# A change to a kernel

A Trainium2 kernel in raw Bass. Each change is traced through the code before it is run; then its result is given, and at the end why.

## The inputs

From the reference program:

~~~python
kernel_name = 'mk_xattn_ffn_d2_seqx_r8_a2c2e6'
~~~

The reference program's inputs, by name, type and shape:

~~~text
x: float32 [4, 256, 128]
ctx_1024: float32 [4, 256, 128]
mask_BxSxS2_ik1: int32 [4, 256, 256]
L0_xattn_wq: float32 [128, 128]
L0_xattn_bq: float32 [128]
L0_xattn_wk: float32 [128, 128]
L0_xattn_bk: float32 [128]
L0_xattn_wv: float32 [128, 128]
L0_xattn_bv: float32 [128]
L0_xattn_wo: float32 [128, 128]
L0_xattn_bo: float32 [128]
L0_xattn_pos_bias: float32 [256, 256]
L0_xattn_gamma: float32 [128]
L0_xattn_beta: float32 [128]
L0_xattn_w1: float32 [128, 512]
L0_xattn_b1: float32 [512]
L0_xattn_w2: float32 [512, 128]
L0_xattn_b2: float32 [128]
L0_ffn_w_gate: float32 [512, 128]
L0_ffn_w_up: float32 [512, 128]
L0_ffn_w_down: float32 [128, 512]
L1_xattn_Wq: float32 [128, 128]
L1_xattn_bq: float32 [128]
L1_xattn_Wk: float32 [128, 128]
L1_xattn_bk: float32 [128]
L1_xattn_Wv: float32 [128, 128]
L1_xattn_bv: float32 [128]
L1_xattn_Wo: float32 [128, 128]
L1_xattn_bo: float32 [128]
L1_ffn_w_red: float32 [128, 16]
L1_ffn_wg: float32 [8, 16]
L1_ffn_W1: float32 [8, 128, 256]
L1_ffn_b1: float32 [8, 256]
L1_ffn_W2: float32 [8, 256, 128]
L1_ffn_b2: float32 [8, 128]
~~~

## The kernel

This version passes the check below. Parts that the changes do not touch are left out, as marked.

~~~python
from contextlib import ExitStack
import concourse.bass as bass
import numpy as np
from concourse import mybir
F32, F16, BF16 = mybir.dt.float32, mybir.dt.float16, mybir.dt.bfloat16
I32, U32 = mybir.dt.int32, mybir.dt.uint32
ACT = mybir.ActivationFunctionType
ALU = mybir.AluOpType
AX = mybir.AxisListType
P = 128
B, T, D = 4, 256, 128
TILES = T // P
WINDOW = 32
HID = 512
HC = HID // P
NH, DK = 16, 8
PRING = 8
KRING = 4
QUADS = NH // 4
NE, EH, NG = 8, 256, 16
EC = EH // P
EPS = 1e-5
MAGIC = 12582912.0
BIG = 61440.0
# ... lines 25 to 31 stand in the diff
SEG = {}
NW = 0
for _name, _n in SEGS:
# ... lines 35 to 38 left out
NB = 0
for _name, _n in BSEGS:
    BSEG[_name] = (NB, NB + _n)
# ... lines 42 to 48 stand in the diff
    CSEG[_name] = (NC_, NC_ + _n)
    NC_ += _n
LN_IN, LN_A, LN_OUT, LN_FFN, LN_ATT, LN_MOE = range(6)
# ... lines 52 to 68 left out
POOL_ROOTS = (7, 11)
def tail_place(n, k):
    return divmod(4 * n + k - TAIL_START, 4 * QUADS)
def tail_at(n, k):
    b, place = tail_place(n, k)
    return (b, TAIL_STEPS.index(place)) if 0 <= b < B - 1 and place in TAIL_STEPS else None
SIGNALS = """
l_x0 l_x1 l_x2 l_x3 l_ctx l_cst l_pos l_gb l_bias l_mbias l_ctxT l_mask l_ffw l_out l_qkv l_wo l_w1 l_w2 l_wk
l_wv l_wq l_wo1 l_m1 l_m2 ones_ready rows_zero id_ready bias_hi bias_ready bias_neg bias_rest mbias_hi mbias_ready zeros_ready w_hi w_lo
w_lo_pool absum means_ready meanc ffscale ffw_r ffw_c ffw_ready kscale pos_masked pos_max ew_done ewT_mm ewT_hi
ewT_ready wgsq router_ready mask_ind count_mm colmask resmask flagsum flag_ready ctxT_hi
# ... lines 80 to 87 stand in the diff
    scope = ExitStack()
    with scope:
        def sb(name, shape, dt=F32):
            return scope.enter_context(nc.sbuf_tensor(name, shape, dt))
        sig = {n: scope.enter_context(nc.semaphore(n)) for n in SIGNALS}
        ps = scope.enter_context(nc.psum_tensor("ps", [P, 8, 512], F32))
        x_in = sb("x_in", [P, B, TILES, D])
        ctx_in = sb("ctx_in", [P, B, TILES, D])
        cst = sb("cst", [P, NC_])
# ... lines 97 to 103 stand in the diff
        w16 = sb("w16", [P, 2, NW], F16)
        ffw16 = sb("ffw16", [P, 3, HID], F16)
        ident = cst[:, CSEG["ident"][0]:CSEG["ident"][1]]
        id16 = sb("id16", [P, P], F16)
        idbig = sb("idbig", [P, P], BF16)
        ones32 = sb("ones32", [P, P])
        ones16 = sb("ones16", [P, T], F16)
# ... lines 111 to 113 left out
        halfs = sb("halfs", [P, 2 * NE])
        roots = sb("roots", [P, NE])
        minus_ones = sb("minus_ones", [P, NE])
        def c(name, rows=P):
            a, b_ = CSEG[name]
            return cst[0:rows, a:b_]
# ... lines 120 to 122 left out
        def w(name, part):
            a, b_ = SEG[name]
            return w16[:, part, a:b_]
# ... lines 126 to 131 left out
        gate_pt = sb("gate_pt", [P, 12 * TILES * T])
        hid_xm = sb("hid_xm", [P, 2 * B * HC * T], F16)
        eb_oT = sb("eb_oT", [P, B * QUADS * T])
        half_b = sb("half_b", [P, B * QUADS * T], F16)
        half_c = sb("half_c", [P, B * QUADS * T], F16)
        def taken(buf, start, n, rows=P):
            return buf[0:rows, start:start + n]
        at = 0
        bias_in = taken(gate_pt, 0, NB, 2)
        at += NB
        bias_h = taken(gate_pt, at, NB // 2, 2).bitcast(F16)
        at += NB // 2
        mbias_in = taken(gate_pt, at, EH + D, 2 * NE)
        at += EH + D
        mbias_h = taken(gate_pt, at, (EH + D) // 2, 2 * NE).bitcast(F16)
        at += (EH + D) // 2
        junk = taken(gate_pt, at, HID)
        at += HID
# ... lines 150 to 156 stand in the diff
        posmax = sb("posmax", [P, TILES])
        ewT = sb("ewT", [P, 2, TILES, T], F16)
        wgsq = sb("wgsq", [NG, NE])
        wnorm = sb("wnorm", [P, 5, NE])
        router = sb("router", [P, NE])
        logits = sb("logits", [P, B, TILES, NE])
        router16 = sb("router16", [P, 2, NE], F16)
# ... lines 164 to 170 stand in the diff
        rstd = sb("rstd", [P, NLN, B, TILES])
        nmean = sb("nmean", [P, NLN, B, TILES])
        nmr = sb("nmr", [P, NLN, B, TILES])
        rows = sb("rows", [P, B, TILES, D])
        emb = sb("emb", [P, B, TILES, D])
        colsA = sb("colsA", [P, 2, B, T], F16)
# ... lines 177 to 179 left out
        colsY = y_mem[:, :].bitcast(F16).rearrange("p (a b n) -> p a b n", a=2, b=B)
        ctxT = colsY
        n_mem = sb("n_mem", [P, 2 * B * T])
        colsN = n_mem[:, 0:B * T].bitcast(F16).rearrange("p (a b n) -> p a b n", a=2, b=B)
# ... lines 184 to 187 left out
        half = B * TILES * 2 * D
        eb = eb_oT[:, 0:half].rearrange("p (b t n) -> p b t n", b=B, t=TILES)
        oT = eb_oT[:, :].rearrange("p (b q n) -> p b q n", b=B, q=QUADS)
        ffw_in = eb_oT[:, half:half + 3 * HID].rearrange("p (k n) -> p k n", k=3)
        g = gate_pt[:, 0:B * TILES * HID].rearrange("p (b t n) -> p b t n", b=B, t=TILES)
        silu = gate_pt[:, B * TILES * HID:].rearrange("p (b n) -> p b n", b=B)
        pt = taken(gate_pt, 0, PRING * TILES * T).rearrange("p (k t n) -> p k t n", k=PRING, t=TILES)
        hid16 = hid_xm[:, :].rearrange("p (a b c n) -> p a b c n", a=2, b=B, c=HC)
        va = hid_xm[:, :].bitcast(F32).rearrange("p (b t h k) -> p b t h k", b=B, t=TILES, h=NH)
        eb16 = hid_xm[:, 0:2 * half].rearrange("p (a b t n) -> p a b t n", a=2, b=B, t=TILES)
        qh = eb_oT[:, 0:half].bitcast(F16).rearrange("p (b h n) -> p b h n", b=B, h=QUADS)
        resmask = wf[:, B * TILES * T:B * TILES * T + B * T].bitcast(BF16).rearrange("p (b t n) -> p b t n", b=B, t=TILES)
        gT = half_b[:, :].rearrange("p (b t c n) -> p b t c n", b=B, t=TILES, c=HC)
# ... lines 201 to 206 stand in the diff
        rden = sb("rden", [P, B, TILES, D])
        y = sb("y", [P, B, TILES, D])
        xb, x1, x2 = x_in, emb, y
        attn, y0, x3, nb, res = th, rden, xb, ctx_in, ctx_in
# ... lines 211 to 218 left out
        qT = qd_mem[:, :].bitcast(F16).rearrange("p (b n) -> p b n", b=B)
        kz = taken(gate_pt, PRING * TILES * T, KRING * 4 * T // 2).bitcast(F16).rearrange(
            "p (r h n) -> p r h n", r=KRING, h=4)
        mx = sb("mx", [P, B, NH, TILES])
        spread = sb("spread", [P, 2, TILES, P], F16)
        qb = sb("qb", [P, 2, T], F16)
        oden = sb("oden", [P, B, TILES, NH])
        top8 = sb("top8", [P, B, TILES, 8])
        topix = sb("topix", [P, B, TILES, 8], U32)
        ntop = sb("ntop", [P, B, TILES])
        onehot = sb("onehot", [P, B, TILES, 2 * NE], F16)
# ... lines 230 to 238 stand in the diff
            return ps[:, u % 2, :]
        def tail_bank(b):
            return ps[:, 7 if b < B - 1 else 6, :]
        def pair(b):
            return ps[:, 2 * b:2 * b + 2, :]
        block = scope.enter_context(nc.Block())
        @block.sync
        def _(sp):
            for b in range(B):
                sp.dma_start(x_in[:, b], x[b]).then_inc(sig[f"l_x{b}"], 16)
            sp.dma_start(cst[:, :], consts).then_inc(sig["l_cst"], 16)
# ... lines 250 to 265 left out
            sp.dma_start(wf32("m2"), weights[:, SEG["m2"][0]:SEG["m2"][1]]).then_inc(sig["l_m2"], 16)
            for b in range(B):
                sp.wait_ge(sig["y_out"], TILES * (b + 1))
                sp.dma_start(out[b], res[:, b]).then_inc(sig["l_out"], 16)
            sp.wait_ge(sig["l_out"], 16 * B)
        @block.gpsimd
        def _(pool):
# ... lines 273 to 280 left out
            def rstd_of(ln, b):
                pool.wait_ge(sig["ln_moments"], nth_norm(ln, b))
                if ln in NMR_TURN:
                    nc.gpsimd.tensor_scalar(nmean[:, ln, b, :], moments[:, ln, b, :, 0], -1.0, 0.0, ALU.mult, ALU.add)
                nc.gpsimd.tensor_scalar(vareps[:, ln, b, :], moments[:, ln, b, :, 1], EPS, 1.0, ALU.add,
                                        ALU.mult).then_inc(sig["ln_vareps"], 1)
                pool.wait_ge(sig["ln_vareps"], nth_norm(ln, b))
                nc.gpsimd.tensor_tensor(rstd[:, ln, b, :], vareps[:, ln, b, :], halfs[:, 0:TILES],
                                        ALU.pow).then_inc(sig["ln_rstd"], 1)
            def rows_shift(ln, b):
                pool.wait_ge(sig["ln_rstd"], nth_norm(ln, b))
# ... lines 292 to 301 left out
            for b in range(B):
                pool.wait_ge(sig["rows_ready"], nth(R_IN, b))
                nc.gpsimd.tensor_tensor(emb[:, b], rows[:, b], ctx_in[:, b], ALU.add).then_inc(sig["emb"], 1)
            pool.wait_ge(sig["l_pos"], 16)
            pool.wait_ge(sig["l_cst"], 16)
            nc.gpsimd.tensor_tensor(posw[:, :, :], posw[:, :, :], c("band").rearrange("p (a n) -> p a n", a=TILES),
                                    ALU.mult).then_inc(sig["pos_masked"], 1)
            nc.gpsimd.tensor_tensor(wgsq[:, :], c("wgT", NG), c("wgT", NG), ALU.mult).then_inc(sig["wgsq"], 1)
# ... lines 310 to 315 left out
            cols = slice(*BPARTS[1])
# ... lines 317 to 321 left out
            nc.gpsimd.tensor_tensor(bias16[0:2, cols], bias16[0:2, cols], bias_in[:, cols], ALU.add).then_inc(sig["bias_rest"], 1)
# ... lines 323 to 335 left out
            nc.gpsimd.tensor_scalar(router16[:, 0], router[:, :], 1.0, 0.0, ALU.mult, ALU.add).then_inc(sig["router_step"], 1)
# ... lines 337 to 351 left out
            nc.gpsimd.tensor_scalar(ffw16[:, :, :].rearrange("p k n -> p (k n)"), ffw_in[:, :, :].rearrange("p k n -> p (k n)"),
                                    -MAGIC, 1.0, ALU.add, ALU.mult).then_inc(sig["ffw_ready"], 1)
# ... lines 354 to 394 left out
            def separated_keys(n):
# ... lines 396 to 399 left out
                for k in range(4):
                    part = slice(32 * k, 32 * k + 32)
                    ins = nc.gpsimd.tensor_scalar(kz[part, n % KRING, k], ka[part, b, quad], 1.0, 0.0, ALU.mult, ALU.add)
                ins.then_inc(sig["kz_ready"], 1)
            pool.wait_ge(sig["kz_zero"], 1)
            pool.wait_ge(sig["ln_rstd"], nth_norm(LN_ATT, B - 1))
            for n in range(KRING):
                separated_keys(n)
            pool.wait_ge(sig["kz_ready"], KRING)
            shift_rows(0)
            shift_rows(1)
            for n in range(B * QUADS):
                if n in POOL_ROOTS:
                    rstd_of(LN_MOE, POOL_ROOTS.index(n))
                    rows_shift(LN_MOE, POOL_ROOTS.index(n))
                if n + 2 < B * QUADS:
                    shift_rows(n + 2)
                if n + KRING < B * QUADS:
                    pool.wait_ge(sig["spread"], n + 3)
                    separated_keys(n + KRING)
# ... lines 420 to 428 stand in the diff
            act.dma_start(ctx_in[:, :, :, :], ctx_rows).then_inc(sig["l_ctx"], 16)
            act.dma_start(gamma_b[:, :], gamma.partition_broadcast(P)).then_inc(sig["l_gb"], 16)
            act.dma_start(beta_b[:, :], beta.partition_broadcast(P)).then_inc(sig["l_gb"], 16)
            act.dma_start(bias_in[:, :], bias).then_inc(sig["l_bias"], 16)
            act.dma_start(mbias_in[:, :], mbias).then_inc(sig["l_mbias"], 16)
# ... lines 434 to 439 left out
            def bias_hi(k):
                cols = slice(*BPARTS[k])
                nc_act(bias_h[:, cols], bias_in[:, cols], ACT.Copy).then_inc(sig["bias_hi"], 1)
            bias_hi(0)
            for b in range(B):
                act.wait_ge(sig["turned"], nth(T_EMB, b))
                nc_act(colsA[:, 0, b], bank(b, 0)[:, 0:T], ACT.Copy).then_inc(sig["cols_hi"], 1)
# ... lines 447 to 467 left out
            nc_act(mbias_h[:, :], mbias_in[:, :], ACT.Copy).then_inc(sig["mbias_hi"], 1)
            for name in ("w1", "w2", "wk", "wv", "wq", "wo1"):
                split_hi(name)
            for b in range(B):
                act.wait_ge(sig["turned"], nth(T_Y, b))
                nc_act(colsY[:, 0, b], bank(b, 1)[:, 0:T], ACT.Copy).then_inc(sig["cols_hi"], 1)
# ... lines 474 to 479 left out
            for b in range(B):
                act.wait_ge(sig["turned"], nth(T_A, b))
                nc_act(a32[:, b], bank(b, 1)[:, 0:T], ACT.Identity, scale=gamma_col, bias=beta_col)
                nc_act(colsN[:, 0, b], bank(b, 1)[:, 0:T], ACT.Identity, scale=gamma_col, bias=beta_col)\
                    .then_inc(sig["cols_hi"], 1)
            act.wait_ge(sig["l_ctxT"], 16)
            nc_act(ctxT[:, 0], ctxT_in, ACT.Copy).then_inc(sig["ctxT_hi"], 1)
            for b in range(B):
                act.wait_ge(sig["hid_mm"], b + 1)
                nc_act(hid16[:, 0, b], pair(b), ACT.Relu).then_inc(sig["hid_hi"], 1)
# ... lines 490 to 492 left out
            for a in range(2):
                cols = slice(2 * a, 2 * a + 2)
# ... lines 495 to 524 left out
            for b in range(B):
                act.wait_ge(sig["turned"], nth(T_QUANT, b))
# ... lines 527 to 548 left out
            for b in range(B):
                act.wait_ge(sig["turned"], nth(T_QUERY, b))
                nc_act(colsA[:, 0, b], bank(b, 0)[:, 0:T], ACT.Copy).then_inc(sig["cols_hi"], 1)
# ... lines 552 to 555 left out
            def out_copy(m):
                act.wait_ge(sig["pv"], 2 * m + 2)
                b, half = divmod(m, 2)
# ... lines 559 to 562 left out
            def tail_act(b, step):
                tb = tail_bank(b)
                if step == 2:
                    act.wait_ge(sig["turned"], nth_of_tail(T_TAIL, b, False))
                    nc_act(colsY[:, 0, b], tb[:, 0:T], ACT.Copy).then_inc(sig["cols_hi"], 1)
                if step == 4:
                    act.wait_ge(sig["turned"], nth_of_tail(T_TAIL, b, True))
                    nc_act(colsN[:, 0, b], tb[:, 0:T], ACT.Copy).then_inc(sig["cols_hi"], 1)
                if step == 6:
                    act.wait_ge(sig["topix"], b + 1)
# ... lines 573 to 575 left out
                    ins.then_inc(sig["expsum"], 1)
                    act.wait_ge(sig["ohT_mm"], b + 1)
                    nc_act(ohT[0:2 * NE, b], tb[0:2 * NE, 0:T], ACT.Copy).then_inc(sig["ohT"], 1)
# ... lines 579 to 582 left out
                nc_act(qb[:, n % 2], ps[:, 6, 0:T], ACT.Copy).then_inc(sig["qb"], 1)
            shifted_query(0)
            def onehot_copy(b, half):
# ... lines 586 to 591 stand in the diff
                for k in range(4):
                    head = 4 * n + k
                    if k == 2 and n + 1 < B * QUADS:
                        shifted_query(n + 1)
                    act.wait_ge(sig["st_mm"], head + 1)
                    if head >= PRING:
                        act.wait_ge(sig["pv"], (head - PRING) // 4 + 1)
# ... lines 599 to 609 left out
            def gelu(b):
                act.wait_ge(sig["moe_h"], b + 1)
                nc_act(gelu32[:, b].rearrange("p c n -> p (c n)"), bank(b, 0), ACT.Gelu).then_inc(sig["gelu"], 1)
                act.wait_ge(sig["gelu"], b + 1)
                nc_act(gelu16[:, 0, b], gelu32[:, b], ACT.Copy).then_inc(sig["gelu_hi"], 1)
# ... lines 615 to 629 left out
        def _(dve):
# ... lines 631 to 635 left out
            def ln_moments(ln, b):
# ... lines 637 to 639 left out
                ins.then_inc(sig["ln_moments"], 1)
            def ln_rows(ln, b, src):
                dve.wait_ge(sig["ln_rstd"], nth_norm(ln, b))
# ... lines 643 to 654 left out
            V.memset(mbias16[:, :].bitcast(F32), 0.0).then_inc(sig["rows_zero"], 1)
            V.memset(ohT[:, :, :].rearrange("p b n -> p (b n)").bitcast(F32), 0.0).then_inc(sig["rows_zero"], 1)
# ... lines 657 to 665 left out
            V.tensor_copy(bias16[SEL_ROW:SEL_ROW + 1, BSEG["bk"][0]:BSEG["bk"][1]].rearrange("p (k n) -> p k n", k=QUADS),
                          c("sel")[SEL_ROW:SEL_ROW + 1].unsqueeze(1).to_broadcast([1, QUADS, P])).then_inc(sig["id_ready"], 1)
# ... lines 668 to 670 left out
            cols = slice(*BPARTS[0])
# ... lines 672 to 674 left out
            for b in range(B):
                dve.wait_ge(sig["cols_hi"], nth(C_EMB, b))
                lo_part(colsA[:, 1, b], bank(b, 0)[:, 0:T], colsA[:, 0, b], "cols_ready")
            dve.wait_ge(sig["pos_masked"], 1)
            V.tensor_reduce(posmax[:, :], posw[:, :, :], AX.X, ALU.max, negate=True).then_inc(sig["pos_max"], 1)
            for b in range(B):
# ... lines 681 to 684 left out
                V.tensor_reduce(kmx[:, b, 0:1], bank(b, 1)[:, T:2 * T], AX.X, ALU.max).then_inc(sig["kmax"], 1)
# ... lines 686 to 705 left out
            for b in range(B):
# ... lines 707 to 709 left out
                V.scalar_tensor_tensor(th[:, b], th[:, b], 1.0, nd[:, :, 0:D], ALU.add, ALU.mult)\
                    .then_inc(sig["ysig"], 1)
            for b in range(B):
                dve.wait_ge(sig["cols_hi"], nth(C_Y, b))
                lo_part(colsY[:, 1, b], bank(b, 1)[:, 0:T], colsY[:, 0, b], "cols_ready")
            for b in range(B):
                dve.wait_ge(sig["attn_mm"], b + 1)
                ln_stats(LN_A, b, lambda t: bank(b, 0)[:, t * D:(t + 1) * D])
                ln_moments(LN_A, b)
            for b in range(B):
                ln_rows(LN_A, b, lambda t: bank(b, 0)[:, t * D:(t + 1) * D])
            for b in range(B):
# ... lines 722 to 729 stand in the diff
            dve.wait_ge(sig["y"], B)
            dve.wait_ge(sig["l_mask"], 16)
            V.tensor_scalar(ind[:, :, :, :].rearrange("p a t n -> p (a t n)"), mask_in.rearrange("p a t n -> p (a t n)"),
                            0.0, None, ALU.is_equal).then_inc(sig["mask_ind"], 1)
            for b in range(B):
                dve.wait_ge(sig["hid_hi"], b + 1)
                V.scalar_tensor_tensor(hid16[:, 1, b].rearrange("p c n -> p (c n)"), pair(b).rearrange("p a n -> p (a n)"),
                                       0.0, hid16[:, 0, b].rearrange("p c n -> p (c n)"), ALU.max, ALU.subtract)\
                    .then_inc(sig["hid_ready"], 1)
            for first in range(0, B, 2):
                two = (first, first + 1)
                for b in two:
                    dve.wait_ge(sig["ff_mm"], b + 1)
                    ln_stats(LN_OUT, b, lambda t: bank(b, 0)[:, t * D:(t + 1) * D])
                    ln_moments(LN_OUT, b)
                for b in two:
                    dve.wait_ge(sig["xb"], b + 1)
                    dve.wait_ge(sig["ln_moments"], nth_norm(LN_OUT, b))
# ... lines 748 to 751 left out
                for b in two:
                    dve.wait_ge(sig["nb"], b + 1)
                    dve.wait_ge(sig["ln_rstd"], nth_norm(LN_OUT, b))
# ... lines 755 to 768 left out
            def quant_scale(b, row):
                dve.wait_ge(sig["amax"], B + 1 + GU_ORDER.index((b, 1)) if row else b + 1)
                V.tensor_scalar(amax[:, b, row, :], amax[:, b, row, :], 1e-5, 1.0 / 127.0, ALU.max, ALU.mult)\
                    .then_inc(sig["amaxc"], 1)
                dve.wait_ge(sig["amaxc"], nth(row // 2, b))
                V.reciprocal(amax[:, b, row + 1, :], amax[:, b, row, :]).then_inc(sig["ascale"], 1)
# ... lines 775 to 787 left out
            V.tensor_tensor(flag_f[:, 0:2], mask_sums[0:1, 0:2], mask_sums[0:1, 2:4], ALU.add).then_inc(sig["flagsum"], 1)
# ... lines 789 to 834 left out
            for b in range(B):
                if b > 1:
                    key_lo(b, 1)
                dve.wait_ge(sig["cols_hi"], nth(C_QUERY, b))
# ... lines 839 to 844 left out
            def head_max(n, i):
                b, quad = divmod(n, QUADS)
                t, pair_of = divmod(i, 2)
                head = 4 * quad + 2 * pair_of
                dve.wait_ge(sig["s_mm"], 4 * n + i + 1)
                V.tensor_reduce(mx[:, b, head:head + 2, t], score_bank(4 * n + i).rearrange("p (h n) -> p h n", h=2),
                                AX.X, ALU.max).then_inc(sig["smax"], 1)
# ... lines 852 to 860 left out
            def tail_dve(b, step):
                tb = tail_bank(b)
                if step < TILES:
                    heads = tb.rearrange("p (h r) -> p h r", h=NH)
                    dve.wait_ge(sig["oR_mm"], TILES * b + step + 1)
                    V.reciprocal(oden[:, b, step], heads[:, :, DK]).then_inc(sig["oden"], 1)
                    dve.wait_ge(sig["oden"], TILES * b + step + 1)
                    V.tensor_tensor(attn[:, b, step].rearrange("p (h k) -> p h k", h=NH), heads[:, :, 0:DK],
                                    oden[:, b, step].unsqueeze(2).to_broadcast([P, NH, DK]), ALU.mult)\
                        .then_inc(sig["attn"], 1)
                if step == 2:
                    dve.wait_ge(sig["cols_hi"], nth_of_tail(C_TAIL, b, False))
                    lo_part(colsY[:, 1, b], tb[:, 0:T], colsY[:, 0, b], "cols_ready")
                if step == 3:
                    dve.wait_ge(sig["wo1_mm"], b + 1)
                    V.tensor_tensor(x3[:, b].rearrange("p t n -> p (t n)"), tb[:, 0:T],
                                    x2[:, b].rearrange("p t n -> p (t n)"), ALU.add).then_inc(sig["x3"], 1)
                    dve.wait_ge(sig["x3"], b + 1)
                    ln_stats(LN_MOE, b, lambda t: x3[:, b, t])
                    ln_moments(LN_MOE, b)
                if step == 4:
                    dve.wait_ge(sig["cols_hi"], nth_of_tail(C_TAIL, b, True))
                    lo_part(colsN[:, 1, b], tb[:, 0:T], colsN[:, 0, b], "cols_ready")
                if step == 5:
                    dve.wait_ge(sig["logit_mm"], b + 1)
# ... lines 886 to 890 left out
                    ins.then_inc(sig["top8"], 1)
                    dve.wait_ge(sig["top8"], b + 1)
# ... lines 893 to 895 left out
                    ins.then_inc(sig["topix"], 1)
                    dve.wait_ge(sig["topix"], b + 1)
                    for t in range(TILES):
                        ins = V.tensor_scalar(onehot[:, b, t], c("iota"), topix[:, b, t, 0:1], None, ALU.is_equal)
                    ins.then_inc(sig["onehot"], 1)
            def masked_tokens(b):
                dve.wait_ge(sig["oh"], 2 * b + 2)
                if b >= 2:
                    dve.wait_ge(sig["moe_h"], b - 1)
                for part in range(2):
                    V.tensor_tensor(xm[b % 2][:, part], oh[:, b % 2],
                                    colsN[:, part, b].unsqueeze(1).to_broadcast([P, NE, T]), ALU.mult)\
                        .then_inc(sig["xm" if part else "xm_hi"], 1)
            for n in range(B * QUADS):
                for k in range(4):
                    if n + 2 < B * QUADS:
                        head_max(n + 2, k)
                    now, before = tail_at(n, k), tail_at(*divmod(4 * n + k - 1, 4))
# ... lines 914 to 917 left out
                    if (n, k) == (B * QUADS - 1, 0):
                        masked_tokens(0)
            def gates(b):
# ... lines 921 to 955 stand in the diff
            tail_dve(2, 5)
            tail_dve(3, 1)
            gates(0)
            gates(1)
# ... lines 960 to 979 stand in the diff
                return nc.tensor.matmul(dst, lhsT, rhs, start=start, stop=stop, skip_group_check=True)
            def product(dst, lhsT, rhs, start=True, stop=True):
                for n, (i, j) in enumerate(PASSES):
                    ins = mm(dst, lhsT(i), rhs(j), start and n == 0, stop and n == len(PASSES) - 1)
                return ins
            def transposed(dst, src):
                return nc.tensor.transpose(dst, src, ident)
            def row_bias(dst, name, stop=True):
                return mm(dst, ones16[:, 0:P], brow(name), False, stop)
            pe.wait_ge(sig["l_cst"], 16)
            for b in range(B):
# ... lines 991 to 993 left out
                ins.then_inc(sig["turned"], 1)
            pe.wait_ge(sig["w_lo"], 1)
            pe.wait_ge(sig["bias_ready"], 1)
            for b in range(B):
# ... lines 998 to 1005 left out
                pe.wait_ge(sig["cols_ready"], nth(C_EMB, b))
                product(bank(b, 1)[:, T:2 * T], lambda i: w("qkv", i)[:, D:2 * D], lambda j: colsA[:, j, b])
                for t in range(TILES):
                    tok = slice(t * P, (t + 1) * P)
# ... lines 1010 to 1013 left out
                for t in range(TILES):
                    tok = slice(t * P, (t + 1) * P)
# ... lines 1016 to 1029 left out
            mm(bank(3, 1)[:, T:T + 3], ones32[:, :], absum[:, :], True, True).then_inc(sig["means_ready"], 1)
            pe.wait_ge(sig["ewT_ready"], 1)
            for b in range(B):
                pe.wait_ge(sig["eb_lo"], b + 1)
                for t in range(TILES):
                    tok = slice(t * P, (t + 1) * P)
# ... lines 1036 to 1039 left out
            for b in range(B):
# ... lines 1041 to 1043 left out
                ins.then_inc(sig["turned"], 1)
# ... lines 1045 to 1047 left out
            for b in range(B):
                pe.wait_ge(sig["cols_ready"], nth(C_Y, b))
                for t in range(TILES):
                    tok = slice(t * P, (t + 1) * P)
# ... lines 1052 to 1057 left out
            for b in range(B):
# ... lines 1059 to 1061 left out
                ins.then_inc(sig["turned"], 1)
            pe.wait_ge(sig["w_lo_pool"], 1)
            for b in range(B):
                pe.wait_ge(sig["cols_ready"], nth(C_A, b))
# ... lines 1066 to 1071 left out
            for b in range(B):
                pe.wait_ge(sig["hid_ready"], b + 1)
                for t in range(TILES):
                    tok = slice(t * P, (t + 1) * P)
# ... lines 1076 to 1100 left out
            for b in range(B):
                for t in range(TILES):
                    tok = slice(t * P, (t + 1) * P)
# ... lines 1104 to 1110 left out
            for b in range(B):
# ... lines 1112 to 1114 left out
                ins.then_inc(sig["turned"], 1)
            pe.wait_ge(sig["ffw_ready"], 1)
            for u, (b, t) in enumerate(GU_ORDER):
                tok = slice(t * P, (t + 1) * P)
# ... lines 1119 to 1124 left out
                mm(bank(b, 1), qT[:, b, tok], ffw16[:, 1], True, True).then_inc(sig["gu_mm"], 1)
# ... lines 1126 to 1141 left out
            for b in range(B):
# ... lines 1143 to 1145 left out
                ins.then_inc(sig["turned"], 1)
            pe.wait_ge(sig["w_lo_pool"], 5)
            pe.wait_ge(sig["zeros_ready"], 2)
            def queries(b):
                pe.wait_ge(sig["cols_ready"], nth(C_QUERY, b))
# ... lines 1151 to 1155 left out
            def scores(n, i, masked):
                b, quad = divmod(n, QUADS)
                t, pair_of = divmod(i, 2)
                if n == 0 and i == 0:
                    pe.wait_ge(sig["qa_ready"], 1)
                if i == 0:
                    pe.wait_ge(sig["kz_ready"], n + 1)
# ... lines 1163 to 1171 left out
            def shift(n):
# ... lines 1173 to 1178 left out
                mm(ps[:, 6, 0:T], id16[:, :], qa[:, b, quad], False, True).then_inc(sig["shift_mm"], 1)
            def shifted_scores(n, k, masked):
# ... lines 1181 to 1186 left out
                for t in range(TILES):
                    tok = slice(t * P, (t + 1) * P)
# ... lines 1189 to 1195 left out
            def weighted_values(n, t):
# ... lines 1197 to 1205 left out
                if t == TILES - 1:
                    ins.then_inc(sig["pv"], 1)
            def tail_step(b, step):
                tb = tail_bank(b)
                if step < TILES:
                    pe.wait_ge(sig["oT"], 2 * b + 2)
                    if step == 0 and 1 <= b < B - 1:
                        pe.wait_ge(sig["ohT"], b)
                    if step == 0 and b == B - 1:
                        pe.wait_ge(sig["qb"], B * QUADS)
                    if step:
                        pe.wait_ge(sig["attn"], TILES * b + step)
                    for k in range(QUADS):
                        ins = transposed(tb[:, k * P:(k + 1) * P], oT[:, b, k, step * P:(step + 1) * P])
                    ins.then_inc(sig["oR_mm"], 1)
                if step == 2:
                    pe.wait_ge(sig["attn"], TILES * (b + 1))
                    for t in range(TILES):
                        ins = transposed(tb[:, t * P:(t + 1) * P], attn[:, b, t])
                    ins.then_inc(sig["turned"], 1)
                if step == 3:
                    pe.wait_ge(sig["w_lo_pool"], 6)
                    pe.wait_ge(sig["cols_ready"], nth_of_tail(C_TAIL, b, False))
                    for t in range(TILES):
                        tok = slice(t * P, (t + 1) * P)
# ... lines 1231 to 1233 left out
                    ins.then_inc(sig["wo1_mm"], 1)
                if step == 4:
# ... lines 1236 to 1238 left out
                    ins.then_inc(sig["turned"], 1)
                if step == 5:
                    pe.wait_ge(sig["router_ready"], 1)
                    pe.wait_ge(sig["cols_ready"], nth_of_tail(C_TAIL, b, True))
                    for t in range(TILES):
                        tok = slice(t * P, (t + 1) * P)
                        ins = product(tb[:, t * NE:(t + 1) * NE], lambda i: colsN[:, i, b, tok], lambda j: router16[:, j])
                    ins.then_inc(sig["logit_mm"], 1)
                if step == 6:
                    pe.wait_ge(sig["onehot"], b + 1)
                    for t in range(TILES):
                        ins = mm(tb[0:2 * NE, t * P:(t + 1) * P], onehot[:, b, t], id16[:, :], True, True)
                    ins.then_inc(sig["ohT_mm"], 1)
            def onehot_columns(b, half):
                pair_of = ONEHOT_PAIRS[b]
                pe.wait_ge(sig["onehot"], b + 1)
                if half or b == 1:
                    pe.wait_ge(sig["oh"], 2 * b + half)
# ... lines 1257 to 1260 left out
                else:
                    pe.wait_ge(sig["ohT"], B)
# ... lines 1263 to 1267 left out
                ins.then_inc(sig["oh_mm"], 1)
# ... lines 1269 to 1302 left out
            def hidden(b, k):
                pe.wait_ge(sig["xm"], b + 1)
                if k == 0:
                    if b == 0:
# ... lines 1307 to 1314 stand in the diff
                            lambda j: xm[b % 2][:, j, e], start=e == 0, stop=False)
# ... lines 1316 to 1338 stand in the diff
            tail_step(2, 5)
            tail_step(3, 1)
# ... lines 1341 to 1345 left out
            tail_step(3, 3)
            onehot_columns(2, 1)
# ... lines 1348 to 1366 stand in the diff
           L1_xattn_bk, L1_xattn_Wv, L1_xattn_bv, L1_xattn_Wo, L1_xattn_bo, L1_ffn_w_red, L1_ffn_wg, L1_ffn_W1,
           L1_ffn_b1, L1_ffn_W2, L1_ffn_b2):
# ... lines 1369 to 1381 left out
    consts = np.zeros((P, NC_), np.float32)
    row = np.arange(P)
    consts[:, CSEG["ident"][0]:CSEG["ident"][1]] = np.eye(P)
    consts[:, CSEG["iota"][0]:CSEG["iota"][1]] = np.tile(np.arange(NE), 2)
    consts[:, CSEG["lo_q"][0]] = np.where((row % 32) // DK == 2, -1.0, 0.0)
    consts[:, CSEG["lo_k"][0]] = np.where((row % 32) // DK == 1, -1.0, 0.0)
    consts[:, CSEG["lo_2"][0]] = np.where(row == 1, -1.0, 0.0)
    consts[:, CSEG["lo_16"][0]] = np.where((row >= NE) & (row < 2 * NE), -1.0, 0.0)
    consts[SEL_ROW, CSEG["sel"][0]:CSEG["sel"][1]] = (row % 32 >= 24) & (row % 32 < 28)
# ... lines 1391 to 1396 stand in the diff
        m = m.reshape(1, QUADS, 4, 32).copy()
        m[:, :, :, rows] = value
# ... lines 1399 to 1429 left out
~~~

## The check

Each version is built for the chip and then run in the instruction-level simulator with its race detector on. The run must end, and the outputs must be finite and agree with the reference within bounds. A version can fail by a data race, a semaphore race, a deadlock, NaN or inf, wrong values, a read of memory that it has not written, or a refusal by the build. The simulator fills memory that was never written with NaN and refuses most reads of bytes that still belong to an earlier tile.

## Change 1, to the kernel above

~~~diff
--- before.py
+++ after.py
@@ -25,7 +25,7 @@
 GU_ORDER = [(pair + i, t) for pair in range(0, B, 2) for t in range(TILES) for i in range(2)]
 ONEHOT_PAIRS = (0, 0, 2, 3)
 ONEHOT_AT = {(QUADS * B - 2, 0): (0, 0), (QUADS * B - 2, 2): (0, 1), (QUADS * B - 1, 0): (1, 0), (QUADS * B - 1, 2): (1, 1)}
-OUT_PAIRS = (0, 1, 0, 1, 2, 3, 0, 1)
+PAIRS = NE // 2
 PASSES = ((0, 0), (0, 1), (1, 0))
 SEGS = [("qkv", 3 * D), ("wo", D), ("w1", HID), ("w2", HID), ("wk", QUADS * P), ("wv", D), ("wq", QUADS * P),
         ("wo1", D), ("m1", NE * EH), ("m2", EC * NE * D)]
@@ -42,7 +42,7 @@
     NB += _n
 BPARTS = (BSEG["qkv"], (BSEG["qkv"][1], NB))
 CSEGS = [("ident", P), ("iota", 2 * NE), ("lo_q", 1), ("lo_k", 1), ("lo_2", 1), ("lo_16", 1), ("sel", P),
-         ("band", 2 * T), ("cols", 3), ("wredT", P), ("wgT", NE)]
+         ("band", 2 * T), ("cols", 3), ("parity", 2), ("wredT", P), ("wgT", NE)]
 CSEG = {}
 NC_ = 0
 for _name, _n in CSEGS:
@@ -80,8 +80,8 @@
 ctxT_ready kproj ka_hi ka_ready vproj va_ready kz_zero kz_ready emb kT_mm kmax kmaxb kdiag kshift ek ekv eb_hi eb_lo numden
 ysig y attn_mm hid_mm hid_hi hid_ready ff_mm xb nb x1 amax amaxc ascale q1 q1T_ready gscale gu_mm
 silu g q2 q2_act q2T_mm q2T_ready down_mm x2 q_mm qa_hi qa_ready s_mm smax spread shift_mm qb st_mm probs pv oT
-oR_mm oden attn wo1_mm x3 logit_mm top8 topix onehot expsum score wsel ohT_mm ohT oh_mm oh xm_hi xm moe_h
-gelu gelu_hi gelu_ready moe_o picked picksum y0 y_out turned cols_hi cols_ready ln_moments ln_vareps ln_rstd
+pmask masked_h part_y oR_mm oden attn wo1_mm x3 logit_mm top8 topix onehot expsum score wsel ohT_mm ohT oh_mm oh xm_hi xm moe_h
+gelu gelu_hi gelu_ready moe_o y_out turned cols_hi cols_ready ln_moments ln_vareps ln_rstd
 ln_stats rows_ready rows_act ln_nmr router_step flagstep logits
 """.split()
 def build_program(nc, x, ctx_rows, ctx_cols, mask, consts, pos, gamma, beta, bias, mbias, ffw, weights, out):
@@ -97,7 +97,8 @@
         gamma_b = sb("gamma_b", [P, D])
         beta_b = sb("beta_b", [P, D])
         bias16 = sb("bias16", [P, NB], F16)
-        mbias16 = sb("mbias16", [P, EH + D], F16)
+        mbias16 = sb("mbias16", [P, EH + D + 2 * D], F16)
+        out_bias = mbias16[:, EH + D:EH + 3 * D]
         wf = sb("wf", [P, HID + SEG["m1"][0]])
         stage = sb("stage", [P, NE * EH])
         mask_in = wf[:, 0:B * TILES * T].bitcast(I32).rearrange("p (b t n) -> p b t n", b=B, t=TILES)
@@ -150,7 +151,6 @@
         ctxT_in = taken(gate_pt, at, B * T).rearrange("p (b n) -> p b n", b=B)
         at += B * T
         gelu32 = taken(gate_pt, 0, B * EC * T).rearrange("p (b c n) -> p b c n", b=B, c=EC)
-        picked = taken(gate_pt, B * EC * T, 2 * NE * D).rearrange("p (k e n) -> p k e n", k=2, e=NE)
         absum = sb("absum", [P, 3])
         mean = sb("mean", [P, 3])
         wscale = sb("wscale", [P, 3])
@@ -164,7 +164,8 @@
         ones_cols = sb("ones_cols", [P, B, T], F16)
         flag_f = sb("flag_f", [1, 3])
         flag_i = sb("flag_i", [1, 1], I32)
-        ka = sb("ka", [P, B, QUADS, T], F16)
+        ka_mem = sb("ka_mem", [P, B * QUADS * T], F16)
+        ka = ka_mem[:, :].rearrange("p (b q n) -> p b q n", b=B, q=QUADS)
         stats = sb("stats", [P, NLN, B, TILES, 6])
         moments = sb("moments", [P, NLN, B, TILES, 2])
         vareps = sb("vareps", [P, NLN, B, TILES])
@@ -201,6 +202,8 @@
         kh = a32_mem[:, :].bitcast(F16).rearrange("p (b h n) -> p b h n", b=B, h=2)
         oh = half_b[:, :].rearrange("p (a e n) -> p a e n", a=2, e=NE)
         qa = half_c[:, :].rearrange("p (b h n) -> p b h n", b=B, h=QUADS)
+        pm = ka_mem[:, :].rearrange("p (b g n) -> p b g n", b=B, g=PAIRS)
+        gm = hid_xm[:, :].rearrange("p (r a g c n) -> p r a g c n", r=2, a=2, g=PAIRS, c=EC)
         gelu16 = half_c[:, :].rearrange("p (a b c n) -> p a b c n", a=2, b=B, c=EC)
         xm_mem = (wf[:, 0:NE * T], stage[:, :])
         xm = [m.bitcast(F16).rearrange("p (a e n) -> p a e n", a=2, e=NE) for m in xm_mem]
@@ -230,9 +233,9 @@
         ejunk = sb("ejunk", [P, B, TILES, NE])
         esum = sb("esum", [P, B, TILES])
         score = sb("score", [P, B, TILES])
-        wsel = sb("wsel", [P, B, TILES, NE])
+        parity = sb("parity", [P, B, TILES, 2])
+        wsel = sb("wsel", [P, B, TILES, 2])
         ohT = sb("ohT", [P, B, T], F16)
-        picksum = sb("picksum", [P, 2, D])
         def bank(b, k):
             return ps[:, 2 * b + k, :]
         def score_bank(u):
@@ -420,9 +423,16 @@
                     pool.wait_ge(sig["kz_ready"], n + KRING + 1)
                 if n == B * QUADS - KRING:
                     split_lo("m2", 10)
+            def pair_masks(b):
+                pool.wait_ge(sig["oh"], 2 * b + 2)
+                two = oh[:, b % 2].rearrange("p (g j) n -> p g j n", j=2)
+                nc.gpsimd.tensor_tensor(pm[:, b], two[:, :, 0], two[:, :, 1], ALU.add).then_inc(sig["pmask"], 1)
+            pool.wait_ge(sig["kz_ready"], B * QUADS)
             for b in range(len(POOL_ROOTS), B):
                 rstd_of(LN_MOE, b)
                 rows_shift(LN_MOE, b)
+                pair_masks(2 * (b - len(POOL_ROOTS)))
+                pair_masks(2 * (b - len(POOL_ROOTS)) + 1)
         @block.scalar
         def _(act):
             nc_act = nc.scalar.activation
@@ -586,6 +596,7 @@
                 act.wait_ge(sig["oh_mm"], 2 * b + half + 1)
                 if b >= 2:
                     act.wait_ge(sig["xm"], b - 1)
+                    act.wait_ge(sig["pmask"], b - 1)
                 nc_act(oh[:, b % 2, 4 * half:4 * half + 4].rearrange("p e n -> p (e n)"),
                        pair(ONEHOT_PAIRS[b]).rearrange("p a n -> p (a n)"), ACT.Copy).then_inc(sig["oh"], 1)
             for n in range(B * QUADS):
@@ -722,8 +733,12 @@
                 dve.wait_ge(sig["cols_hi"], nth(C_A, b))
                 lo_part(colsN[:, 1, b], a32[:, b], colsN[:, 0, b], "cols_ready")
             dve.wait_ge(sig["mbias_hi"], 1)
-            V.scalar_tensor_tensor(mbias16[0:2 * NE, :], mbias_h[:, :], c("lo_16", 2 * NE), mbias_in[:, :], ALU.mult, ALU.add)\
+            V.scalar_tensor_tensor(mbias16[0:2 * NE, 0:EH + D], mbias_h[:, :], c("lo_16", 2 * NE), mbias_in[:, :], ALU.mult, ALU.add)\
                 .then_inc(sig["mbias_ready"], 1)
+            dve.wait_ge(sig["mbias_ready"], 1)
+            for j in range(2):
+                V.tensor_scalar(out_bias[0:2 * NE, j * D:(j + 1) * D], mbias16[0:2 * NE, EH:EH + D],
+                                c("parity")[0:2 * NE, j:j + 1], None, ALU.mult).then_inc(sig["mbias_ready"], 1)
             dve.wait_ge(sig["ffw_r"], 1)
             V.tensor_scalar(ffw_in[:, :, :].rearrange("p k n -> p (k n)"), ffw_in[:, :, :].rearrange("p k n -> p (k n)"),
                             MAGIC + 1.0, MAGIC - 1.0, ALU.min, ALU.max).then_inc(sig["ffw_c"], 1)
@@ -921,35 +936,36 @@
                 dve.wait_ge(sig["expsum"], b + 1)
                 V.reciprocal(score[:, b], esum[:, b]).then_inc(sig["score"], 1)
                 dve.wait_ge(sig["onehot"], b + 1)
-                dve.wait_ge(sig["score"], b + 1)
-                for t in range(TILES):
-                    ins = V.tensor_scalar(wsel[:, b, t], onehot[:, b, t, 0:NE], score[:, b, t:t + 1], None, ALU.mult)
-                ins.then_inc(sig["wsel"], 1)
+                V.tensor_reduce(parity[:, b], onehot[:, b, :, 0:NE].rearrange("p t (g j) -> p t j g", j=2), AX.X,
+                                ALU.add).then_inc(sig["score"], 1)
+                dve.wait_ge(sig["score"], 2 * b + 2)
+                V.tensor_tensor(wsel[:, b], parity[:, b], score[:, b].unsqueeze(2).to_broadcast([P, TILES, 2]), ALU.mult)\
+                    .then_inc(sig["wsel"], 1)
             def gelu_lo(b):
                 dve.wait_ge(sig["gelu_hi"], b + 1)
                 lo_part(gelu16[:, 1, b], gelu32[:, b], gelu16[:, 0, b], "gelu_ready")
-                for t in range(TILES):
-                    ins = V.scalar_tensor_tensor(y0[:, b, t], bank(b, 1)[:, t * D:(t + 1) * D], score[:, b, t:t + 1],
-                                                 x3[:, b, t], ALU.mult, ALU.add)
-                ins.then_inc(sig["y0"], 1)
-            def pick(u):
-                b, t = divmod(u, TILES)
-                pair_of = OUT_PAIRS[u]
-                dve.wait_ge(sig["moe_o"], u + 1)
+            def masked_hidden(b):
+                dve.wait_ge(sig["pmask"], b + 1)
+                if b == 0:
+                    dve.wait_ge(sig["pv"], B * QUADS)
+                if b >= 2:
+                    dve.wait_ge(sig["moe_o"], TILES * (b - 1))
+                for part in range(2):
+                    if part:
+                        dve.wait_ge(sig["gelu_ready"], b + 1)
+                    V.tensor_tensor(gm[:, b % 2, part],
+                                    gelu16[:, part, b].unsqueeze(1).to_broadcast([P, PAIRS, EC, T]),
+                                    pm[:, b].unsqueeze(2).to_broadcast([P, PAIRS, EC, T]), ALU.mult)\
+                        .then_inc(sig["masked_h"], 1)
+            def finish(b):
                 dve.wait_ge(sig["wsel"], b + 1)
-                if u >= 2:
-                    dve.wait_ge(sig["picksum"], u - 1)
-                V.tensor_tensor(picked[:, u % 2], pair(pair_of).rearrange("p a (e n) -> p (a e) n", n=D),
-                                wsel[:, b, t].unsqueeze(2).to_broadcast([P, NE, D]), ALU.mult)\
-                    .then_inc(sig["picked"], 1)
-                dve.wait_ge(sig["picked"], u + 1)
-                if u >= 2:
-                    dve.wait_ge(sig["y_out"], u - 1)
-                V.tensor_reduce(picksum[:, u % 2], picked[:, u % 2].rearrange("p e n -> p n e"), AX.X, ALU.add)\
-                    .then_inc(sig["picksum"], 1)
-                dve.wait_ge(sig["picksum"], u + 1)
-                dve.wait_ge(sig["y0"], b + 1)
-                V.tensor_tensor(res[:, b, t], picksum[:, u % 2], y0[:, b, t], ALU.add).then_inc(sig["y_out"], 1)
+                for t in range(TILES):
+                    dve.wait_ge(sig["moe_o"], TILES * b + t + 1)
+                    V.scalar_tensor_tensor(y0[:, b, t], bank(b, 1)[:, t * 2 * D:t * 2 * D + D], wsel[:, b, t, 0:1],
+                                           x3[:, b, t], ALU.mult, ALU.add).then_inc(sig["part_y"], 1)
+                    dve.wait_ge(sig["part_y"], TILES * b + t + 1)
+                    V.scalar_tensor_tensor(res[:, b, t], bank(b, 1)[:, t * 2 * D + D:(t + 1) * 2 * D], wsel[:, b, t, 1:2],
+                                           y0[:, b, t], ALU.mult, ALU.add).then_inc(sig["y_out"], 1)
             tail_dve(2, 4)
             masked_tokens(1)
             tail_dve(3, 0)
@@ -960,20 +976,23 @@
             tail_dve(3, 2)
             tail_dve(3, 3)
             gelu_lo(0)
+            masked_hidden(0)
             masked_tokens(2)
-            gelu_lo(1)
             tail_dve(3, 4)
             tail_dve(3, 5)
-            pick(0)
+            gelu_lo(1)
+            masked_hidden(1)
+            masked_tokens(3)
             gates(2)
-            masked_tokens(3)
+            gates(3)
+            finish(0)
             gelu_lo(2)
-            pick(1)
-            gates(3)
-            pick(2)
+            masked_hidden(2)
+            finish(1)
             gelu_lo(3)
-            for u in range(3, B * TILES):
-                pick(u)
+            masked_hidden(3)
+            finish(2)
+            finish(3)
         @block.tensor
         def _(pe):
             def mm(dst, lhsT, rhs, start, stop):
@@ -1307,8 +1326,6 @@
                         pe.wait_ge(sig["oh"], 4)
                     if b == 1:
                         pe.wait_ge(sig["probs"], 4 * B * QUADS)
-                    for t in range(TILES):
-                        mm(bank(b, 1)[:, t * D:(t + 1) * D], ohT[:, b, t * P:(t + 1) * P], mbias16[:, EH:EH + D], True, True)
                 dst = bank(b, 0)[:, k * T:(k + 1) * T]
                 for e in range(NE):
                     product(dst, lambda i: w("m1", i)[:, e * EH + k * P:e * EH + (k + 1) * P],
@@ -1316,23 +1333,20 @@
                 ins = mm(dst, mbias16[:, k * P:(k + 1) * P], ohT[:, b], False, True)
                 if k == EC - 1:
                     ins.then_inc(sig["moe_h"], 1)
-            def outputs(u):
-                b, t = divmod(u, TILES)
+            def outputs(b, t):
                 tok = slice(t * P, (t + 1) * P)
-                pair_of = OUT_PAIRS[u]
-                pe.wait_ge(sig["gelu_ready"], max(b, pair_of) + 1)
-                pe.wait_ge(sig["y0"], max(b, pair_of) + 1)
-                if pair_of in OUT_PAIRS[:u]:
-                    pe.wait_ge(sig["picked"], u - OUT_PAIRS[:u][::-1].index(pair_of))
-                for half in range(2):
+                dst = bank(b, 1)[:, t * 2 * D:(t + 1) * 2 * D]
+                pe.wait_ge(sig["masked_h"], 2 * b + 2)
+                mm(dst, ohT[:, b, tok], out_bias, True, False)
+                for g in range(PAIRS):
                     for k in range(EC):
-                        col = k * NE * D + half * 4 * D
-                        ins = product(bank(pair_of, half), lambda i: gelu16[:, i, b, k, tok],
-                                      lambda j: w("m2", j)[:, col:col + 4 * D], start=k == 0, stop=k == EC - 1)
+                        col = (k * NE + 2 * g) * D
+                        ins = product(dst, lambda i: gm[:, b % 2, i, g, k, tok], lambda j: w("m2", j)[:, col:col + 2 * D],
+                                      start=False, stop=g == PAIRS - 1 and k == EC - 1)
                 ins.then_inc(sig["moe_o"], 1)
             tail_step(2, 4)
             pe.wait_ge(sig["w_lo_pool"], 7)
-            pe.wait_ge(sig["mbias_ready"], 1)
+            pe.wait_ge(sig["mbias_ready"], 3)
             pe.wait_ge(sig["ohT"], 1)
             tail_step(3, 0)
             hidden(0, 0)
@@ -1348,19 +1362,21 @@
             hidden(1, 1)
             pe.wait_ge(sig["w_lo_pool"], 8)
             tail_step(3, 4)
-            outputs(0)
+            outputs(0, 0)
             tail_step(3, 5)
             hidden(2, 0)
             tail_step(3, 6)
             onehot_columns(3, 0)
             hidden(2, 1)
             onehot_columns(3, 1)
-            outputs(1)
-            outputs(2)
+            outputs(0, 1)
+            outputs(1, 0)
+            outputs(1, 1)
             hidden(3, 0)
             hidden(3, 1)
-            for u in range(3, B * TILES):
-                outputs(u)
+            for b in range(2, B):
+                for t in range(TILES):
+                    outputs(b, t)
 def kernel(x, ctx_1024, mask_BxSxS2_ik1, L0_xattn_wq, L0_xattn_bq, L0_xattn_wk, L0_xattn_bk, L0_xattn_wv, L0_xattn_bv,
            L0_xattn_wo, L0_xattn_bo, L0_xattn_pos_bias, L0_xattn_gamma, L0_xattn_beta, L0_xattn_w1, L0_xattn_b1,
            L0_xattn_w2, L0_xattn_b2, L0_ffn_w_gate, L0_ffn_w_up, L0_ffn_w_down, L1_xattn_Wq, L1_xattn_bq, L1_xattn_Wk,
@@ -1391,6 +1407,7 @@
     i, j = np.arange(T).reshape(TILES, P).T[:, :, None], np.arange(T)[None, None, :]
     consts[:, CSEG["band"][0]:CSEG["band"][1]] = (np.abs(i - j) < WINDOW).reshape(P, TILES * T)
     consts[:, CSEG["cols"][0]:CSEG["cols"][1]] = np.stack([np.asarray(L0_xattn_bk), np.asarray(L0_xattn_gamma), np.asarray(L0_xattn_beta)], 1)
+    consts[:, CSEG["parity"][0]:CSEG["parity"][1]] = row[:, None] % 2 == np.arange(2)
     consts[0:NG, CSEG["wredT"][0]:CSEG["wredT"][1]] = np.asarray(L1_ffn_w_red).T
     consts[0:NG, CSEG["wgT"][0]:CSEG["wgT"][1]] = np.asarray(L1_ffn_wg).T
     def mask_rows(m, rows, value):
~~~

### Trace

1. The diff, in order.
- Constants: `OUT_PAIRS` goes, `PAIRS` = 4 comes; `CSEGS` gains `parity` (2 columns).
- Semaphores: `pmask`, `masked_h`, `part_y` come; `picked`, `picksum`, `y0` go.
- `mbias16` grows by 2·D columns, viewed as `out_bias`; `picked` and `picksum` go; `ka` becomes a view of `ka_mem`.
- `pm` views `ka_mem`; `gm` views `hid_xm`; `parity` is new and `wsel` shrinks.
- Pool: `pair_masks`, with a `kz_ready` wait. ACT: an extra `pmask` wait before overwriting `oh`.
- DVE: `mbias16` slice, two `out_bias` writes, new `gates`, `masked_hidden`, `finish`, new order.
- PE: `hidden` loses the bias matmuls; `outputs(b, t)` accumulates into half of `bank(b, 1)`; the `mbias_ready` wait becomes 3; new order.
- Host: `parity` values.

2. Shapes. `ka_mem` holds 4·4·256 = 4096 halves and `pm` needs 4·4·256. `hid_xm` holds 8192 halves and `gm` needs 2·2·4·2·256 = 8192. Per partition, `mbias16` adds 512 B, `cst` 8 B and `parity` 64 B, while `picksum` frees 1024 B and `wsel` frees 192 B. The total falls.

3. Is `out_bias` defined in all rows that `mm(dst, ohT[:, b, tok], out_bias, True, False)` reads? The memset covers all of `mbias16[:, :]`, and 640 halves bitcast evenly to 320 words. Rows 0..15 are then written from `mbias16[0:16, EH:EH + D]` after `mbias_ready` >= 1. Each write increments, giving 3 in all, which PE awaits. Rows e and e+8 share a parity because 8 is even, so the high and low bias parts land in the same half. Sound.

4. Does `pm` overwrite live keys? The printed reader `separated_keys` copies `ka` to `kz` with one increment per n, so 16 by the end, and Pool waits for `kz_ready` >= 16. `scores` waits on `kz_ready`; its operands are left out, but the `oh` copies for item 0 come at n = 14, when scores run ahead by two. No printed line gives a later `ka` reader.

5. Masks. `pair_masks(b)` waits for `oh` >= 2b+2. ACT reuses slot b%2 at b=2 after `pmask` >= 1, and at b=3 after `pmask` >= 2, alongside `xm` >= 1 and 2. Pool's operands are SBUF, so the PSUM ban on GpSimd is not touched.

6. Could Pool block the chain? Its order is LN_MOE 2, masks 0 and 1, LN_MOE 3, masks 2 and 3. LN_MOE 2 needs `tail_dve(2, 3)`, earlier than the explicit `tail_dve(2, 4)`. Masks 0 and 1 need `oh` 2 and 4. LN_MOE 3 needs `tail_dve(3, 3)`, which precedes `masked_hidden(0)`. No cycle there.

7. DVE against PE. `outputs(0, 0)` needs `masked_h` 2, given before `masked_tokens(2)`. `hidden(2, 0)` needs `xm` 3, given before `tail_dve(3, 4)`. `masked_tokens(3)` needs `oh` 8, from `onehot_columns(3, 1)`, ahead of `outputs(0, 1)` on PE; that block needs `ohT` 4, which follows `tail_dve(3, 5)`. `masked_hidden(2)` needs `moe_o` 2 and `masked_hidden(3)` needs 4; PE reaches those with `masked_h` 2 and 4. `gelu_lo(3)` needs `hidden(3, 1)`, which needs `xm` 4. The chain ends. The ACT tail order is left out, but its printed waits fit.

8. `gm` over `va`: `masked_hidden(0)` waits for `pv` >= 16, all value products. Slot 0 is reused at b=2 after `moe_o` 2, slot 1 at b=3 after `moe_o` 4. Part 0 reads the high half after `gelu_hi`, part 1 waits for `gelu_ready`. The access patterns have three free dimensions. Ordered.

9. Values. For expert e = 2g+j, `pm` keeps pair g, and the weights slice `(k * NE + 2 * g) * D` of width 2·D yields both experts of the pair, j selecting the half. `parity` sums the one-hot over g in an F32 output, and `wsel` = parity·score zeroes the unwanted half. `score` counts 2 per b and the wait is 2b+2. The result is x3 + score·(out + bias), as before. `y_out` still gives 2 per b.

10. Accumulation flags. `outputs(b, 1)` starts a group in the same bank as the finished `outputs(b, 0)`. The Trainium skill's PSUM page says the start clears written-bits over the bank but not data, so the t=0 sums survive.

11. PSUM reads by `finish(b)`. Both halves, columns 0:256 for t=0 and 256:512 for t=1, are in one 2 KiB bank, 2b+1. For t=0 DVE waits only `dve.wait_ge(sig["moe_o"], TILES * b + t + 1)`, then reads `bank(b, 1)[:, 0:D]`. Does anything hold PE's t=1 matmuls off? `outputs` waits only for `masked_h` >= 2b+2, already met by t=0. The removed waits on `y0` and `picked` were what tied PE to DVE's readings.

12. By hand at b=0: the read waits for `moe_o` 1, yet `outputs(0, 1)` comes much later on PE, after `onehot_columns(3, 1)`. DVE gets there after `masked_tokens(3)` and two `gates`, so the times may miss each other, but no semaphore separates them. At b=1 `finish(1)` t=0 needs 3 while `outputs(1, 1)` makes 4: the same gap, though `masked_hidden(2)` stands between. At b=3, `masked_hidden(3)` releases PE with `masked_h` 8; DVE does the four short operations of `finish(2)` and waits for `moe_o` 7. PE increments it at the end of `outputs(3, 0)` and goes straight into the 25 matmuls of `outputs(3, 1)` in bank 7, while DVE reads bank 7, all quadrants.

13. Do disjoint columns excuse that? The Trainium skill's PSUM page says no: TensorE writing and VectorE reading one bank × quadrant together collide even at disjoint columns, and the guard must be per bank. The printed older stages such as `attn_mm` and `gelu` signal only once the whole bank is filled.

14. Weighing. Masks, aliases, counts and arithmetic hold, and no cycle shows. The fault is the t=0 read in `finish`, unordered with `outputs(b, 1)` in one bank, and practically sure to overlap at b=3. The forecast is a PSUM bank conflict.

Verdict before the run: it fails with a data race (chance of passing: 21 in 100).

### Result

The version failed with a data race.

~~~text
PsumBankConflict: PSUM bank conflict (core 0): DVE READ(ps) and the earlier PE WRITE(ps) both use PSUM bank 1, partitions 0-31, and nothing orders them: the earlier instruction is PE instruction #1403 and engine DVE is only synchronized with PE instructions through #1378.
Prior Instruction I-4840 :  PE Matmult out=[dt.float32@ps_set+768:[[4096, 128], [1, 256]]] in=[dt.float16@w16_set+6656:[[13824, 128], [1, 256]], dt.float16@hid_xm_set+3968:[[8192, 128], [1, 128]]] start_tensor_calc=False stop_tensor_calc=True tile_size=(128, 128) tile_position=(0, 0)  update:S[moe_o]++1
Current Instruction I-1819 : DVE TensorScalarPtr wait:S[moe_o]>=1 out=[dt.float32@rden_set:[[1024, 128], [1, 128]]] in=[dt.float32@ps_set+512:[[4096, 128], [1, 128]], dt.float32@wsel_set:[[16, 128], [1, 1]], dt.float32@x_in_set:[[1024, 128], [1, 128]]] op0=AluOpType.mult reverse0=False op1=AluOpType.add reverse1=False apply_transpose=False is_tensor_scalar_addr=False is_scalar_tensor_tensor=True is_tensor_tensor_scan=False negate_second_output=False  update:S[part_y]++1
~~~

## Trying a fix

Steps 11 to 13 found it: I-1819 is `finish(0)`, t=0, reading bank 1 from 512 after `moe_o` >= 1; I-4840, writing 768 onward, ends `outputs(0, 1)`. DVE must wait for both token halves; `TILES * (b + 1)` supplies that for every b.

~~~diff
--- before.py
+++ after.py
@@ -961,5 +961,5 @@
                 dve.wait_ge(sig["wsel"], b + 1)
                 for t in range(TILES):
-                    dve.wait_ge(sig["moe_o"], TILES * b + t + 1)
+                    dve.wait_ge(sig["moe_o"], TILES * (b + 1))
                     V.scalar_tensor_tensor(y0[:, b, t], bank(b, 1)[:, t * 2 * D:t * 2 * D + D], wsel[:, b, t, 0:1],
                                            x3[:, b, t], ALU.mult, ALU.add).then_inc(sig["part_y"], 1)
~~~

Both reads in `finish(b)` now follow the last matmul into bank 2b+1, and no later printed step writes that bank. The longer wait closes no cycle: `outputs(b, 1)` needs the same `masked_h` 2b+2, given before `finish(b)`, and `hidden(2, 1)` and `onehot_columns(3, 1)` are served before `finish(0)`. No count or space changes. A hidden fault in the later masks or ACT's left-out order remains possible. Chance of passing: 88 in 100.

The patched version passed the check.

The pass confirms that the longer wait removes the conflict for all four items and that no other fault shows in the simulator; it was not run on a chip. The patch cures the fault with no more order than the bank needs. It gives up the overlap of tile 0's readout with tile 1's matmuls; the mask design stays. The second wait in each `finish(b)` is now met already. No other printed place needs mending.

## Why change 1 failed

The deciding rule is in the Trainium skill's PSUM page: TensorE and VectorE must be kept apart by bank × quadrant, even at disjoint columns. Before the change, `pick` waited for `moe_o` after both halves of its pair were filled, and PE waited for `y0` and `picked` before rewriting a pair. On a chip an overlap raises `PSUM_COLLISION` and returns wrong data.

The trace in hindsight. Steps 11 to 13 decided it: shared bank, tile-0 wait only, no return wait on PE. Step 12 already worked through b=0, the item reported, though step 14 leaned on b=3 for the actual overlap. One sentence of step 13 is only partly backed by the printed lines: "The printed older stages such as `attn_mm` and `gelu` signal only once the whole bank is filled". It holds for `gelu`, which ACT increments after waiting for `moe_h`, given by PE at `k == EC - 1`; the PE lines of `attn_mm` are left out. The pass of the patched version settles the doubts on cycles, masks and values in the simulator. Steps 4, 6 and 7 leaned on left-out lines: the scores' operands, the tail placement and ACT's tail order.

To carry over. When a change puts two accumulation results in one PSUM bank and reads each as it finishes, check that each read is ordered against every write to that bank on the same 32-partition quadrants, by a wait on the reader or a return wait on the writer, since disjoint columns do not separate TensorE from VectorE.
